# A change to a kernel

A Trainium2 kernel in raw Bass. Each change is traced through the code before it is run; then its result is given, and at the end why.

## The inputs

From the reference program:

~~~python
kernel_name = 'mk_gnn_preln_d2_gnn_r8_0a64fb'
~~~

The reference program's inputs, by name, type and shape:

~~~text
x: float32 [12500, 32]
src: int32 [212500]
dst: int32 [212500]
edge_attr_32: float32 [212500, 32]
edge_attr_4: float32 [212500, 4]
L0_gnn_weight: float32 [32, 32]
L0_gnn_bias: float32 [32]
L1_gnn_W1: float32 [32, 64]
L1_gnn_b1: float32 [64]
L1_gnn_W2: float32 [64, 256]
L1_gnn_b2: float32 [256]
L1_gnn_si_w0: float32 [8, 8]
L1_gnn_si_w1: float32 [8, 8]
~~~

## The kernel

This version passes the check below. Parts that the changes do not touch are left out, as marked.

~~~python
from contextlib import ExitStack
import numpy as np
import concourse.bass as bass
from concourse import mybir
ALU = mybir.AluOpType
ACT = mybir.ActivationFunctionType
F32 = mybir.dt.float32
BF16 = mybir.dt.bfloat16
I32 = mybir.dt.int32
AX = mybir.AxisListType.X
P = 128
N_NODES, N_EDGES = 12500, 212500
FEAT, HID, MUL = 32, 64, 8
BR = 4
BLOCK = P * BR
BLOCKS = -(-N_NODES // BLOCK)
NR = BLOCKS * BR
NODES = P * NR
BR_LOG, BLOCK_LOG = BR.bit_length() - 1, BLOCK.bit_length() - 1
TILES = 8
CHUNK = TILES * P
RING = 4
CHUNKS = -(-N_EDGES // (CHUNK * RING)) * RING
ITERS = CHUNKS // RING
WIN = 68
ACC_W = NODES + WIN
EARLY = 32
EARLY_ITERS = EARLY // RING
A_ITERS = EARLY // 2
A_UNITS = A_ITERS * (RING + 2)
REG_ITERS = ITERS - EARLY_ITERS
# ... lines 32 to 34 left out
EPS = 1e-5
ALPHA, C110, SI_SCALE = 0.25, 1.0 / np.sqrt(3.0), 1.0 / np.sqrt(float(MUL))
HB = 16
HBATCH = CHUNKS * TILES // HB
# ... lines 39 to 44 stand in the diff
    assert CHUNKS % (2 * HB // TILES) == 0 and CHUNKS % 2 == 0
    with ExitStack() as ctx:
        def sb(name, shape, dt=F32):
            return ctx.enter_context(nc.sbuf_tensor(name, shape, dt))
        def sem(name):
            return ctx.enter_context(nc.semaphore(name))
        table1 = nc.dram_tensor("table1", [NODES, FEAT], F32).ap()
# ... lines 52 to 58 stand in the diff
        xc = sb("xc", [P, NR, FEAT])
        hn = sb("hn", [P, NR, FEAT])
        stat = sb("stat", [P, 4, NR])
# ... lines 62 to 68 stand in the diff
        part = sb("part", [P, 1])
        idx = sb("idx", [P, RING, TILES], I32)
        g = sb("g", [P, RING, TILES, FEAT + 1])
        sh = sb("sh", [P, RING, TILES, 4])
        onehot = sb("onehot", [P, 2, TILES, WIN])
        dst_x = sb("dst_x", [P, TILES])
        ef = sb("ef", [P, CHUNK])
        hid = sb("hid", [P, 2, 512])
        q = sb("q", [P, 2, TILES, 48])
        vsh = sb("vsh", [P, TILES, MUL, 3])
        prod_a = sb("prod_a", [P, 2, TILES, 128])
# ... lines 80 to 85 stand in the diff
        b1_s = sb("b1_s", [HID, 1])
        w2_s = sb("w2_s", [P, 4 * MUL * MUL])
        sel_a_s = sb("sel_a_s", [P, FEAT])
        sel_b_s = sb("sel_b_s", [96, FEAT])
        hist = acc_b[:, :].bitcast(BF16)
        T_ALL = CHUNKS * TILES
        o = 0
        dig_p = msg_b[:, :, :, :].rearrange("p b t k -> p (b t k)").bitcast(BF16)[:, 0:T_ALL]
        dig_r, o = hist[:, o:o + T_ALL], o + T_ALL
        oh_p, o = hist[:, o:o + 2 * P * HB].rearrange("p (b j t) -> p b j t", b=2, t=HB), o + 2 * P * HB
        oh_r, o = hist[:, o:o + 2 * NR * HB].rearrange("p (b j t) -> p b j t", b=2, t=HB), o + 2 * NR * HB
        zero_b, o = hist[:, o:o + P], o + P
        early_at = -(-o // 2)
        early = acc_b[:, early_at:early_at + EARLY * TILES * FEAT]
        assert early_at + EARLY * TILES * FEAT <= ACC_W
# ... lines 101 to 106 stand in the diff
        early_src = ef[:, :].bitcast(I32)
        early_digit = flat_b[:, 0:CHUNK].bitcast(I32)
        early_sel = flat_b[:, CHUNK:CHUNK + TILES * NR].rearrange("p (t r) -> p t r", r=NR)
# ... lines 110 to 115 stand in the diff
        later = early_r_all[0:1, 0:2 * later_w].rearrange("a (b c) -> a b c", b=2)
        early_norm = flat_q[:, TILES * (FEAT + 1):TILES * (FEAT + 2)]
        early_mean = flat_q[:, TILES * (FEAT + 2):TILES * (FEAT + 3)]
        early_x = flat_q[:, TILES * (FEAT + 3):TILES * (2 * FEAT + 3)].rearrange("p (t f) -> p t f", f=FEAT)
        src_loaded, dst_loaded, dstc_loaded, x_loaded, par_loaded = (
            sem(n) for n in ("src_loaded", "dst_loaded", "dstc_loaded", "x_loaded", "par_loaded"))
        bounds_done, bounds_out, bounds_in = sem("bounds_done"), sem("bounds_out"), sem("bounds_in")
        iota_done = sem("iota_done")
        hist_ready, hist_used, degrees_done = sem("hist_ready"), sem("hist_used"), sem("degrees_done")
        dve_chain = sem("dve_chain")
        params_clear = sem("params_clear")
        zero_ready, acc_a_clear, weights_scaled = sem("zero_ready"), sem("acc_a_clear"), sem("weights_scaled")
        kept = sem("kept")
        early_src_in, early_digits = sem("early_src_in"), sem("early_digits")
        early_p_ready, early_norm_psum, early_g_ready = (
            sem("early_p_ready"), sem("early_norm_psum"), sem("early_g_ready"))
        table1_ready, table1_out = sem("table1_ready"), sem("table1_out")
        table2_ready, table2_out = sem("table2_ready"), sem("table2_out")
        idx_in = [sem(f"idx_in{j}") for j in range(RING)]
        sh_in = [sem(f"sh_in{j}") for j in range(RING)]
        ef_in = [sem(f"ef_in{j}") for j in range(RING)]
# ... lines 137 to 142 stand in the diff
        prodb_ready, reduced, messages_ready = sem("prodb_ready"), sem("reduced"), sem("messages_ready")
        seg2_done, added2 = sem("seg2_done"), sem("added2")
        turned, turned_used = sem("turned"), sem("turned_used")
        acc_b_clear = sem("acc_b_clear")
        slots_opened = sem("slots_opened")
        root_asked, root_given = sem("root_asked"), sem("root_given")
        x_copied, x_shifted, x_added = (sem(n) for n in ("x_copied", "x_shifted", "x_added"))
        opened = [sem(f"opened{k}") for k in range(2)]
        rows_ready = sem("rows_ready")
        mid_go, mid_chain, fin_go = sem("mid_go"), sem("mid_chain"), sem("fin_go")
        sums_there = sem("sums_there")
        fin_ready, out_ready, out_stored = sem("fin_ready"), sem("out_ready"), sem("out_stored")
        def by_block(dram):
            return dram.rearrange("(b p r) f -> p b r f", p=P, r=BR)
        def blocks_of(tile):
            return tile[:, :, :].rearrange("p (b r) f -> p b r f", r=BR)
        def wait(eng, s, value):
            if not isinstance(value, int) or value > 0:
                eng.wait_ge(s, value)
        def over_iterations(eng, body):
            body(0)
            with eng.Fori(1, ITERS - 1) as i:
                body(i)
            body(ITERS - 1)
        def final_blocks(eng, c):
            return eng.value_load(row_i[0:1, 2, bass.ds(c, 1)], min_val=0, max_val=BLOCKS - 1)
# ... lines 169 to 172 left out
        def other_blocks(eng, done, finish):
            with eng.Fori(eng.snap(done, min_val=0, max_val=BLOCKS - 1), BLOCKS) as b:
# ... lines 175 to 179 left out
        def by_column(staged):
            return staged.rearrange("f (p r) -> f r p", r=BR)
        def block_rows(dram, b):
            return by_block(dram)[:, bass.ds(b, 1), :, :].rearrange("p b r f -> p (b r) f")
        def block_columns(tile, b):
            return tile[:, bass.ds(b * BR, BR), :]
        assert BLOCK <= CHUNK and 2 * BLOCK <= NR * FEAT
        staged1 = ef[0:FEAT + 1, 0:BLOCK]
        flat_hn = hn[:, :, :].rearrange("p r f -> p (r f)")
# ... lines 189 to 195 stand in the diff
        @block.sync
        def _(sp):
            for j in range(RING):
                sp.dma_start(idx[:, j, :], src_chunks[j]).then_inc(idx_in[j], 16)
                if j == 0:
                    sp.dma_start(blocks_of(x), by_block(x_rows)).then_inc(x_loaded, 16)
            sp.dma_start(src_i, src_all).then_inc(src_loaded, 16)
# ... lines 203 to 205 left out
            sp.dma_start(b_l0_s[:, :], b_l0.to_broadcast([P, FEAT])).then_inc(par_loaded, 16)
# ... lines 207 to 209 left out
            sp.wait_ge(params_clear, 1)
            sp.dma_start(w2_s[0:HID + 1, :], w2).then_inc(par_loaded, 16)
            sp.dma_start(sel_a_s[:, :], sel_a).then_inc(par_loaded, 16)
# ... lines 213 to 226 stand in the diff
                sp.dma_start(bounds[k:k + 1, :].rearrange("a (q s) -> (a q) s", s=2), mm_c[:, k, :]).then_inc(bounds_out, 16)
# ... lines 228 to 237 stand in the diff
            for j in range(RING):
                sp.dma_start(ef[32 * j:32 * j + 32, :], edge_t[j]).then_inc(ef_in[j], 16)
            sp.wait_ge(rows_ready, 1)
            blocks2 = counter(sp, "sp_blocks2")
            def store(b):
                sp.wait_ge(out_ready, b + 1)
                sp.dma_start(block_rows(out, b), block_columns(xc, b)).then_inc(out_stored, 16)
            with sp.Fori(0, ITERS - 1) as i:
                final = final_blocks(sp, RING * i + (LOOK - 1))
                for j in range(RING):
# ... lines 248 to 254 stand in the diff
                                 load_from(sh_chunks, c + RING)).then_inc(sh_in[j], 16)
                next_block(sp, blocks2, final, store)
            next_block(sp, blocks2, final_blocks(sp, RING * (ITERS - 1) + (LOOK - 1)), store)
            other_blocks(sp, blocks2, store)
            sp.wait_ge(out_stored, 16 * BLOCKS)
        @block.gpsimd
        def _(pool):
            pool.iota(iota_all[:, :], [[1, P]], base=0, channel_multiplier=0,
# ... lines 263 to 274 stand in the diff
                        ).then_inc(gathered[j], 16)
            def kept_four_before(c, j):
                wait(pool, kept, c - RING + 1)
            def used_in(first_unit, per_iteration, position):
                def free(i):
                    return lambda c, j: pool.wait_ge(
                        onehot1_ready, first_unit + per_iteration * i + position[j] + 3)
                return free
            gather(0, x_rows, 0, kept_four_before)
# ... lines 284 to 296 stand in the diff
            pool.memset(hid[HID:P, :, :], 0.0).then_inc(acc_b_clear, 1)
            pool.wait_ge(acc_b_clear, 2)
            pool.memset(hid[HID:HID + 1, :, :], 1.0).then_inc(acc_b_clear, 1)
            pool.wait_ge(table2_out, 16 * BLOCKS)
            over_iterations(pool, lambda i: gather(
                i, table2, i + ITERS, lambda c, j: wait(pool, d_ready, c - RING + 1)))
        @block.scalar
        def _(act):
# ... lines 305 to 307 left out
            def keep(i):
                for j in range(RING):
                    act.wait_ge(gathered[j], GATH * (i + 1))
                    dest = early[:, bass.ds((RING * i + j) * (TILES * FEAT), TILES * FEAT)]
                    act.activation(dest.rearrange("p (t f) -> p t f", f=FEAT), g[:, j, :, 0:FEAT],
                                   ACT.Copy).then_inc(kept, 1)
            square_root(1)
            with act.Fori(0, EARLY_ITERS - 1) as i:
# ... lines 316 to 318 left out
            act.dma_start(by_block(table1), blocks_of(hn)).then_inc(table1_out, 16)
            keep(EARLY_ITERS - 1)
            def next_sources(e):
                act.wait_ge(early_digits, e + 1)
                row = src_rows[e + 1:e + 2, :] if isinstance(e, int) else src_rows[bass.ds(e + 1, 1), :]
                act.dma_start(early_src, row.to_broadcast([P, CHUNK])).then_inc(early_src_in, 16)
            with act.Fori(0, EARLY - 1) as e:
                next_sources(e)
            def mid_block(b):
                for k in range(2):
                    act.wait_ge(root_asked, 2 * b + (3 + k))
                    act.activation(root[:, 0:BR], stat[:, 1, 0:BR], ACT.Sqrt).then_inc(root_given, 1)
# ... lines 331 to 334 left out
            with act.Fori(A_ITERS, REG_ITERS) as i:
                next_block(act, blocks1, final_blocks(act, RING * i + (EARLY + LOOK)), mid_block)
            other_blocks(act, blocks1, mid_block)
            act.wait_ge(acc_b_clear, 1)
            for n in range(-(-NR // 4)):
                k = min(4, NR - 4 * n)
                act.wait_ge(turned, n + 1)
                dest = acc_b[64:96, bass.ds(4 * n // BR * BLOCK, BLOCK)].rearrange(
                    "f (p r) -> f r p", r=BR)[:, 4 * n % BR:4 * n % BR + k, :]
                act.activation(dest, ps[0:32, S_BANK + n % 2, 0:128 * k].rearrange("f (r p) -> f r p", p=P),
                               ACT.Copy).then_inc(turned_used, 1)
            def relu(i, j, h):
                if isinstance(i, int) and i >= ITERS:
                    return
                act.wait_ge(hidden_psum, 2 * (RING * i + j) + h + 1)
                act.activation(hid[0:HID, h, :], ps[0:HID, H_BANK + h, :], ACT.Relu,
                               bias=b1_s[:, 0:1]).then_inc(hidden_ready, 1)
            def coefs(i, j):
# ... lines 353 to 359 stand in the diff
                    act.activation(q[:, j % 2, t, 8:40], g[:, j, t, 0:FEAT], ACT.Copy, scale=sh[:, j, t, 0:1])
                act.activation(q[:, j % 2, :, 40:48], g[:, j, :, 0:MUL], ACT.Copy).then_inc(coefs_ready, 1)
            def after(i, j, n):
# ... lines 363 to 375 left out
        def _(pe):
            windows = [counter(pe, f"pe_windows{k}") for k in range(2)]
            deg = ps[:, H_BANK, 0:NR]
            pe.wait_ge(zero_ready, 1)
            pe.matmul(deg, zero_b, zero_b[:, 0:NR], start=True, stop=False, skip_group_check=True)
            def count(i):
                for b in range(2):
                    pe.wait_ge(hist_ready, 2 * i + b + 1)
                    for t in range(HB):
                        mm = pe.matmul(deg, oh_p[:, b, :, t], oh_r[:, b, :, t], start=False, stop=False,
                                       skip_group_check=True)
                    mm.then_inc(hist_used, 1)
            with pe.Fori(0, HBATCH // 2) as i:
                count(i)
            pe.matmul(deg, zero_b, zero_b[:, 0:NR], start=False, stop=True,
                      skip_group_check=True).then_inc(degrees_done, 1)
            def segment_sums(oh, lhs, j, b, done, layer):
                groups = [(lhs[0], 0, 0)] if layer == 0 else [(lhs[0], 0, 0), (lhs[1], 128, 1)]
                for rows, col, _ in groups:
                    for t in range(TILES):
                        r = rows(t)
                        m = r.shape[1]
                        mm = pe.matmul(ps[0:m, S_BANK + b, col:col + WIN], r, oh(t),
                                       start=(t == 0), stop=(t == TILES - 1))
                mm.then_inc(done, 1)
            def window_sums(c, lhs, j, b, done, layer):
                span = pe.value_load(row_i[0:1, 1, bass.ds(c, 1)], min_val=0, max_val=NODES)
                with pe.Fori(0, span + 1, WIN):
# ... lines 404 to 406 left out
            def take(n, c, j, b, rows):
                pe.wait_ge(onehot1_ready, n + 1)
                wait(pe, added1, n - 1)
                window_sums(c, [rows], j, b, seg1_done, 0)
            def early_norms(e):
                pe.wait_ge(early_p_ready, e + 1)
                for t in range(TILES):
# ... lines 414 to 419 stand in the diff
                    if is_early:
                        pe.wait_ge(early_g_ready, 2 * i + k + 1)
                        take(n, 2 * i + k, 0, pos % 2, lambda t: early_g[:, t, :])
# ... lines 423 to 433 stand in the diff
                        next_block(pe, blocks1, final_blocks(pe, RING * i + (EARLY + LOOK)), mid_block)
            blocks1 = counter(pe, "pe_blocks1")
            def mid_block(b):
                pe.wait_ge(mid_go, b + 1)
                for r in range(BR):
                    mm = pe.matmul(mid_ps[:, r, :], by_column(staged1)[:, r, :],
# ... lines 440 to 451 stand in the diff
                wait(pe, turned_used, n - 1)
                for r in range(4 * n, min(NR, 4 * n + 4)):
                    k = (r - 4 * n) * P
                    mm = pe.transpose(ps[0:32, S_BANK + n % 2, k:k + P], hn[:, r, :], ident[:, :])
                mm.then_inc(turned, 1)
# ... lines 457 to 459 left out
            def beyond(i, j, h):
                return isinstance(i, int) and i >= ITERS
            def hidden(i, j, h):
# ... lines 463 to 467 left out
                wait(pe, hidden_ready, k - 1)
                pe.matmul(ps[0:HID, H_BANK + h, :], w1_s[32 * j:32 * j + 32, :],
                          ef[32 * j:32 * j + 32, 512 * h:512 * h + 512], start=True, stop=True,
                          tile_position=(32 * j, 0)).then_inc(hidden_psum, 1)
            def weights(i, j, h):
# ... lines 473 to 476 left out
                wait(pe, weights_used, k - 1)
                for t in range(4):
                    mm = pe.matmul(w_ps[h][:, t, :], hid[:, h, P * t:P * t + P], w2_s[:, :], start=True, stop=True)
                mm.then_inc(weights_ready, 1)
            def messages_of(b):
                return [lambda t: prod_a[:, b, t, :], lambda t: msg_b[:, b, t, :]]
            def layer2(i):
                for j in range(RING):
# ... lines 485 to 491 left out
                    wait(pe, added2, c - 1)
# ... lines 493 to 501 left out
            pe.wait_ge(turned_used, -(-NR // 4))
            blocks2 = counter(pe, "pe_blocks2")
            def out_block(b):
                pe.wait_ge(fin_go, b + 1)
                for r in range(BR):
                    pe.matmul(fin_ps[:, r, :], by_column(staged2[0])[:, r, :], sel_a_s[:, :],
                              start=True, stop=False)
                    mm = pe.matmul(fin_ps[:, r, :], by_column(staged2[1])[:, r, :], sel_b_s[:, :],
                                   start=False, stop=True)
                mm.then_inc(fin_ready, 1)
# ... lines 512 to 514 left out
        def _(dve):
# ... lines 516 to 523 left out
            def link(ins):
                chain[0] += 1
                ins.then_inc(dve_chain, 1)
                dve.wait_ge(dve_chain, chain[0])
# ... lines 528 to 530 left out
            def rsqrt(v, y, link=link, number=None):
# ... lines 532 to 539 left out
                link(dve.tensor_tensor(t, y, y, ALU.mult))
                link(dve.tensor_tensor(t, t, v, ALU.mult))
                link(dve.tensor_scalar(t, t, -0.5, 1.5, ALU.mult, ALU.add))
                link(dve.tensor_tensor(y, y, t, ALU.mult))
            def centre(x, xc, hn, link=link, number=None):
                n = x.shape[1]
                total, v = stat[:, 0, 0:n], stat[:, 1, 0:n]
                link(dve.tensor_reduce(total, x, AX, ALU.add))
                link(dve.tensor_scalar(v, total, -1.0 / FEAT, None, ALU.mult))
                link(dve.tensor_tensor(xc, x, v[:, :, None].to_broadcast([P, n, FEAT]), ALU.add))
                link(dve.tensor_tensor(hn, xc, xc, ALU.mult))
                link(dve.tensor_reduce(total, hn, AX, ALU.add))
                link(dve.tensor_scalar(v, total, 1.0 / FEAT, EPS, ALU.mult, ALU.add))
# ... lines 553 to 557 left out
            for iota, m in ((iota_p, P), (iota_r, NR)):
                link(dve.tensor_copy(iota, iota_all[:, 0:m, None].to_broadcast([P, m, HB])))
            dve.wait_ge(x_loaded, 16)
            centre(x[:, :, :], xc[:, :, :], hn[:, :, :])
            dve.wait_ge(src_loaded, 16)
            link(dve.tensor_scalar(src_p, src_i, BR_LOG, P - 1, ALU.logical_shift_right, ALU.bitwise_and))
            link(dve.tensor_scalar(src_b, src_i, BLOCK_LOG, BR_LOG, ALU.logical_shift_right,
# ... lines 565 to 570 stand in the diff
                for b in range(2):
                    n = 2 * i + b
                    wait(dve, hist_used, n - 1)
                    for iota, dig, oh, m in ((iota_p, dig_p, oh_p, P), (iota_r, dig_r, oh_r, NR)):
                        ins = dve.tensor_tensor(oh[:, b, :, :], iota,
                                                dig[:, None, bass.ds(n * HB, HB)].to_broadcast([P, m, HB]),
                                                ALU.is_equal)
                    ins.then_inc(hist_ready, 1)
            count(0)
            with dve.Fori(1, HBATCH // 2) as i:
                count(i)
            dve.wait_ge(degrees_done, 1)
            link(dve.tensor_scalar(stat[:, 1, :], ps[:, H_BANK, 0:NR], 1.0, None, ALU.max))
            rsqrt(stat[:, 1, :], norm_src[:, :])
# ... lines 585 to 590 stand in the diff
            dve.wait_ge(dst_loaded, 16)
            link(dve.tensor_copy(dst_rel[:, :], dst_i))
            dve.memset(acc_a[:, :], 0.0).then_inc(acc_a_clear, 1)
            link(dve.memset(early_g[:, :, FEAT:FEAT + 1], 1.0))
            dve.wait_ge(bounds_in, 32)
            link(dve.tensor_tensor(dst_rel[:, :].rearrange("p (c t) -> p c t", t=TILES),
                                   dst_rel[:, :].rearrange("p (c t) -> p c t", t=TILES),
                                   bound[:, 0, :, None].to_broadcast([P, CHUNKS, TILES]), ALU.subtract))
            link(dve.tensor_copy(row_i[:, 0, :], bound[0:1, 0, :]))
            link(dve.tensor_tensor(row_i[:, 1, :], bound[0:1, 1, :], bound[0:1, 0, :], ALU.subtract))
            link(dve.memset(later, float(NODES - 1)))
            link(dve.tensor_copy(later[:, 0, 0:CHUNKS - 1], bound[0:1, 0, 1:CHUNKS]))
            shift, k = 1, 0
            while shift < CHUNKS:
                link(dve.tensor_tensor(later[:, 1 - k, 0:CHUNKS], later[:, k, 0:CHUNKS],
                                       later[:, k, shift:shift + CHUNKS], ALU.min))
                shift, k = 2 * shift, 1 - k
            link(dve.tensor_copy(row_i[:, 2, :], later[:, k, 0:CHUNKS]))
            link(dve.tensor_scalar(row_i[:, 2, :], row_i[:, 2, :], BLOCK_LOG, None, ALU.logical_shift_right))
            dve.sem_inc(rows_ready, 1)
            def make_onehot(c, b, done):
                dve.tensor_tensor(onehot[:, b, :, :], iota_all[:, None, 0:WIN].to_broadcast([P, TILES, WIN]),
                                  dst_rel[:, bass.ds(c * TILES, TILES)][:, :, None].to_broadcast([P, TILES, WIN]),
                                  ALU.is_equal).then_inc(done, 1)
            def add_sums(at, b, layer, done):
                if layer == 0:
                    parts = [(acc_a, FEAT + 1, 0)]
                else:
                    parts = [(acc_a, P, 0), (acc_b, MW, 128)]
                for acc, m, col in parts:
                    here = acc[0:m, bass.ds(at, WIN)]
                    ins = dve.tensor_tensor(here, here, ps[0:m, S_BANK + b, col:col + WIN], ALU.add)
                ins.then_inc(done, 1)
            def bounds_of(c):
                return (dve.value_load(row_i[0:1, 0, bass.ds(c, 1)], min_val=0, max_val=NODES - 1),
                        dve.value_load(row_i[0:1, 1, bass.ds(c, 1)], min_val=0, max_val=NODES))
# ... lines 627 to 629 left out
            def more_windows(c, b, base, span, layer):
                with dve.If(span > WIN - 1):
                    dve.reg_add(copied, copied, 1)
                    dve.tensor_copy(dst_x[:, :], dst_rel[:, bass.ds(c * TILES, TILES)]).then_inc(x_copied, 1)
                    with dve.Fori(WIN, span + 1, WIN) as off:
# ... lines 635 to 637 left out
                        dve.tensor_scalar(dst_x[:, :], dst_x[:, :], -float(WIN), None, ALU.add).then_inc(x_shifted, 1)
                        dve.wait_ge(x_shifted, n)
                        dve.tensor_tensor(onehot[:, b, :, :], iota_all[:, None, 0:WIN].to_broadcast([P, TILES, WIN]),
                                          dst_x[:, :, None].to_broadcast([P, TILES, WIN]),
                                          ALU.is_equal).then_inc(opened[layer], 1)
                        wait_sums(layer)
# ... lines 644 to 649 stand in the diff
                                  ALU.bitwise_and).then_inc(early_digits, 1)
                dve.wait_ge(early_digits, e + 1)
                dve.tensor_scalar(early_p, early_digit, part[:, 0:1], None,
                                  ALU.is_equal).then_inc(early_p_ready, 1)
                dve.tensor_tensor(early_r, iota_all[:, None, 0:NR].to_broadcast([P, TILES, NR]),
                                  dig_r[:, bass.ds(e * TILES, TILES)][:, :, None].to_broadcast([P, TILES, NR]),
                                  ALU.is_equal).then_inc(early_r_ready, 1)
                dve.wait_ge(kept, EARLY)
                dve.tensor_copy(early_x, early[:, bass.ds(e * (TILES * FEAT), TILES * FEAT)].rearrange(
                    "p (t f) -> p t f", f=FEAT)).then_inc(early_chain, 1)
                dve.wait_ge(early_chain, EARLY_LINKS * e + 1)
                dve.tensor_reduce(early_mean, early_x, AX, ALU.add).then_inc(early_chain, 1)
                dve.wait_ge(early_chain, EARLY_LINKS * e + 2)
                dve.tensor_scalar(early_mean, early_mean, -1.0 / FEAT, None, ALU.mult).then_inc(early_chain, 1)
                dve.wait_ge(early_chain, EARLY_LINKS * e + 3)
                dve.tensor_tensor(early_x, early_x, early_mean[:, :, None].to_broadcast([P, TILES, FEAT]),
                                  ALU.add).then_inc(early_chain, 1)
            def early_rows(e):
                dve.wait_ge(early_norm_psum, e + 1)
                dve.wait_ge(early_r_ready, e + 1)
                for b in range(2):
                    half = slice(4 * b, 4 * b + 4)
                    ins = dve.tensor_tensor(early_sel[:, half, :], early_r[:, half, :],
                                            ps[:, W_BANK + b, 0:4 * NR].rearrange("p (t r) -> p t r", r=NR), ALU.mult)
                ins.then_inc(early_chain, 1)
                dve.wait_ge(early_chain, EARLY_LINKS * e + 5)
                dve.tensor_reduce(early_norm, early_sel, AX, ALU.add).then_inc(early_chain, 1)
                dve.wait_ge(early_chain, EARLY_LINKS * e + 6)
                dve.scalar_tensor_tensor(
                    out=early_g[:, :, 0:FEAT],
                    in0=early_x,
                    scalar=0.0, in1=early_norm[:, :, None].to_broadcast([P, TILES, FEAT]),
                    op0=ALU.max, op1=ALU.mult).then_inc(early_g_ready, 1)
            def take(n, c, b):
                base, span = bounds_of(c)
                wait_sums(0)
                wait(dve, added1, n)
# ... lines 687 to 689 left out
            def beside_early(i):
                for pos, (is_early, k) in enumerate(UNITS):
                    nxt_i, nxt_pos = (i, pos + 1) if pos + 1 < len(UNITS) else (i + 1, 0)
                    nxt_early, nxt_k = UNITS[nxt_pos]
                    if nxt_early:
                        early_onehots(2 * i + nxt_k)
                    make_onehot(2 * i + nxt_k if nxt_early else RING * nxt_i + (EARLY + nxt_k),
# ... lines 697 to 707 stand in the diff
                    take(n, RING * i + (EARLY + j), j % 2)
                    if j == LOOK:
                        def block_of_sums(b):
                            dve.wait_ge(added1, n + 1)
                            dve.sem_inc(sums_there, 1)
                            mid_block(b)
                        next_block(dve, blocks1, final, block_of_sums)
            early_r_ready, early_chain = sem("early_r_ready"), sem("early_chain")
            blocks1 = counter(dve, "dve_blocks1")
            def mid_block(b):
                step = [0]
                def link(ins):
                    step[0] += 1
                    ins.then_inc(mid_chain, 1)
                    dve.wait_ge(mid_chain, b * MID_LINKS + step[0])
                dve.tensor_copy(staged1, acc_a[0:FEAT + 1, bass.ds(b * BLOCK, BLOCK)]).then_inc(mid_go, 1)
                x_b, hn_b = block_columns(x, b), block_columns(hn, b)
                xc_b, new_x, squares = (xc[:, k * BR:(k + 1) * BR, :] for k in range(3))
                v, y = stat[:, 1, 0:BR], stat[:, 3, 0:BR]
# ... lines 727 to 729 left out
                link(dve.tensor_tensor(xc_b, mid_ps[:, :, 0:FEAT], y[:, :, None].to_broadcast([P, BR, FEAT]), ALU.mult))
                link(dve.tensor_tensor(xc_b, xc_b, b_l0_s[:, None, :].to_broadcast([P, BR, FEAT]), ALU.add))
                dve.scalar_tensor_tensor(out=new_x, in0=xc_b, scalar=0.0, in1=x_b, op0=ALU.max, op1=ALU.add)
                link(dve.scalar_tensor_tensor(out=x_b, in0=xc_b, scalar=0.0, in1=x_b, op0=ALU.max, op1=ALU.add))
                centre(new_x, xc_b, squares, link, 2 * b + 4)
                y = stat[:, 2, 0:BR, None].to_broadcast([P, BR, MUL])
                link(dve.scalar_tensor_tensor(out=hn_b[:, :, 0:MUL], in0=xc_b[:, :, 0:MUL], scalar=0.0, in1=y,
                                              op0=ALU.max, op1=ALU.mult))
                for m in range(3):
                    link(dve.scalar_tensor_tensor(
                        out=hn_b[:, :, MUL + MUL * m:MUL + MUL * m + MUL], in0=xc_b[:, :, MUL + m:FEAT:3],
# ... lines 741 to 747 stand in the diff
            dve.wait_ge(par_loaded, 16 * N_PARAMS)
            dve.wait_ge(table1_out, 16)
            with dve.Fori(A_ITERS, REG_ITERS - 1) as i:
                alone(i)
            alone(REG_ITERS - 1)
            dve.wait_ge(added1, CHUNKS)
            other_blocks(dve, blocks1, mid_block)
            link(dve.memset(acc_a[:, :], 0.0))
            link(dve.tensor_scalar(w2_s[:, 0:64], w2_s[:, 0:64], float(ALPHA * C110), None, ALU.mult))
            link(dve.tensor_scalar(w2_s[:, 64:256], w2_s[:, 64:256], float(ALPHA), None, ALU.mult))
            dve.tensor_scalar(sel_b_s[64:96, :], sel_b_s[64:96, :], float(SI_SCALE), None,
                              ALU.mult).then_inc(weights_scaled, 1)
            def d_coefs(i, j):
# ... lines 761 to 764 left out
                dve.tensor_tensor(vsh[:, :, :, :], g[:, j, :, MUL:FEAT].rearrange("p t (m i) -> p t i m", m=3),
                                  sh[:, j, :, None, 1:4].to_broadcast([P, TILES, MUL, 3]),
                                  ALU.mult).then_inc(vsh_ready, 1)
                dve.wait_ge(vsh_ready, c + 1)
                dve.tensor_reduce(q[:, b, :, 0:MUL], vsh[:, :, :, :], AX, ALU.add).then_inc(d_ready, 1)
            onehot2_ready = sem("onehot2_ready")
            def products(c, j, h):
# ... lines 772 to 781 left out
                dve.tensor_tensor(
                    prod_b[:, h, :, 3, :].rearrange("p t (i o) -> p t i o", o=MUL),
                    w[:, :, 192:256].rearrange("p t (i o) -> p t i o", o=MUL),
                    qt[:, :, 40:48, None].to_broadcast([P, 4, MUL, MUL]), ALU.mult).then_inc(prodb_ready, 1)
                if h == 0:
                    dve.wait_ge(d_ready, c + 1)
                dve.tensor_tensor(
                    prod_a[:, b, 4 * h:4 * h + 4, :].rearrange("p t (k o) -> p t k o", o=MUL),
                    w[:, :, 0:128].rearrange("p t (k o) -> p t k o", o=MUL),
                    qt[:, :, 0:16, None].to_broadcast([P, 4, 16, MUL]), ALU.mult).then_inc(weights_used, 1)
                dve.wait_ge(prodb_ready, k + 1)
                dve.tensor_reduce(
                    msg_b[:, b, 4 * h:4 * h + 4, 0:32].rearrange("p t (g o) -> p t g o", o=MUL),
                    prod_b[:, h, :, :, :].rearrange("p t g (i o) -> p t g o i", o=MUL),
                    AX, ALU.add).then_inc(reduced, 1)
            def finish_messages(c, j):
                b = j % 2
                dve.wait_ge(reduced, 2 * c + 2)
                dve.tensor_tensor(
                    msg_b[:, b, :, 32:56].rearrange("p t (m o) -> p t m o", m=3),
                    msg_b[:, b, :, None, 24:32].to_broadcast([P, TILES, 3, MUL]),
                    sh[:, j, :, 1:4, None].to_broadcast([P, TILES, 3, MUL]), ALU.mult).then_inc(messages_ready, 1)
            def join_sums(c, b, base, span):
                wait_sums(1)
                wait(dve, added2, c)
# ... lines 807 to 809 left out
            def layer2(i):
                for j in range(RING):
                    c = RING * i + j
                    b = j % 2
                    first = isinstance(c, int) and c == 0
# ... lines 815 to 834 left out
            def stage(b):
                dve.tensor_copy(staged2[0], acc_a[:, bass.ds(b * BLOCK, BLOCK)])
                dve.tensor_copy(staged2[1], acc_b[0:96, bass.ds(b * BLOCK, BLOCK)]).then_inc(fin_go, 1)
            def out_block(b):
                dve.wait_ge(fin_ready, b + 1)
                dve.tensor_tensor(block_columns(xc, b), block_columns(x, b), fin_ps, ALU.add).then_inc(out_ready, 1)
            d_coefs(0, 0)
            products(0, 0, 0)
            dve.wait_ge(turned_used, -(-NR // 4))
            over_iterations(dve, layer2)
            join_sums(CHUNKS - 1, (CHUNKS - 1) % 2, *bounds_of(CHUNKS - 1))
            dve.wait_ge(added2, CHUNKS)
# ... lines 847 to 859 left out
def kernel(x, src, dst, edge_attr_32, edge_attr_4, L0_gnn_weight, L0_gnn_bias, L1_gnn_W1, L1_gnn_b1,
# ... lines 861 to 873 left out
    mm = MUL * MUL
# ... lines 875 to 908 left out
~~~

## The check

Each version is built for the chip and then run in the instruction-level simulator with its race detector on. The run must end, and the outputs must be finite and agree with the reference within bounds. A version can fail by a data race, a semaphore race, a deadlock, NaN or inf, wrong values, a read of memory that it has not written, or a refusal by the build. The simulator fills memory that was never written with NaN and refuses most reads of bytes that still belong to an earlier tile. The race detector takes semaphore waits and drains, with what follows from them, as order. Queue order serves between TensorE's matmuls and transposes, except in the row-tile case below; on another engine it does not order a compute instruction's write after an earlier compute instruction's read, whatever the distance. It also counts as data races, when nothing orders them, two engines on one PSUM bank and 32-partition quadrant, reads included; two matmuls from different row tiles of one tiling mode into one bank and quadrant; and two Pool instructions in which different Q7 cores both read or both write the same 16 partitions, the cores being counted from each operand's start partition. A wait on an engine's compute instruction covers its earlier compute instructions. Most reads of SBUF or PSUM bytes last written under another tensor's name are refused, padding included.

## Change 1, to the kernel above

~~~diff
--- before.py
+++ after.py
@@ -39,6 +39,12 @@
 EARLY_LINKS = 6
 MID_LINKS = 24
 MW = 56
+GROUP = 16
+GROUP_LOG = GROUP.bit_length() - 1
+GROUPS = -(-NODES // (P * GROUP))
+TAKEN = TILES - 1
+MADE = TAKEN
+M_UNITS = REG_ITERS * RING
 def gnn_program(nc, x_rows, src_all, src_chunks, src_rows, dst_all, dst_chunks, edge_t, sh_chunks,
                 w_l0, b_l0, w1, b1, w2, skip_w, sel_a, sel_b, ident_in, out):
     assert EARLY % RING == 0 and REG_ITERS > A_ITERS + 1
@@ -52,7 +58,7 @@
         table2 = nc.dram_tensor("table2", [NODES, FEAT], F32).ap()
         bounds = nc.dram_tensor("bounds", [2, CHUNKS], F32).ap()
         ps = ctx.enter_context(nc.psum_tensor("ps", [P, 8, 512], F32))
-        W_BANK, H_BANK, S_BANK = 0, 4, 6
+        W_BANK, R_BANK, H_BANK, S_BANK = 0, 2, 4, 6
         acc_a = sb("acc_a", [P, ACC_W])
         acc_b = sb("acc_b", [P, ACC_W])
         x = sb("x", [P, NR, FEAT])
@@ -62,7 +68,6 @@
         norm_src = sb("norm_src", [P, NR])
         root = sb("root", [P, NR])
         dst_rel = sb("dst_rel", [P, CHUNKS * TILES])
-        bound = sb("bound", [P, 2, CHUNKS])
         row_i = sb("row_i", [1, 3, CHUNKS], I32)
         mm_c = sb("mm_c", [CHUNKS // 2, 2, 2])
         iota_all = sb("iota_all", [P, P])
@@ -80,6 +85,9 @@
         prod_b = sb("prod_b", [P, 2, 4, 4, 64])
         msg_b = sb("msg_b", [P, 2, TILES, MW])
         ident = sb("ident", [P, P])
+        split_s = sb("split_s", [P, 2, GROUPS, GROUP * FEAT], BF16)
+        low = sb("low", [P, CHUNKS])
+        first = sb("first", [P, GROUPS])
         w_l0_s = sb("w_l0_s", [FEAT + 1, FEAT + 1])
         b_l0_s = sb("b_l0_s", [P, FEAT])
         w1_s = sb("w1_s", [P, HID])
@@ -101,6 +109,15 @@
         iotas = prod_a[:, :, :, :].rearrange("p b t k -> p (b t k)").bitcast(BF16)
         iota_p = iotas[:, 0:P * HB].rearrange("p (j t) -> p j t", t=HB)
         iota_r = iotas[:, P * HB:(P + NR) * HB].rearrange("p (j t) -> p j t", t=HB)
+        after_mid = 3 * BR * FEAT
+        split = [split_s[:, 0, :, :], split_s[:, 1, :, :],
+                 xc[:, :, :].rearrange("p r f -> p (r f)")[:, after_mid:after_mid + GROUPS * GROUP * FEAT // 2].bitcast(
+                     BF16).rearrange("p (k w) -> p k w", k=GROUPS)]
+        after_split = after_mid + GROUPS * GROUP * FEAT // 2
+        bound = xc[:, :, :].rearrange("p r f -> p (r f)")[:, after_split:after_split + 2 * CHUNKS].rearrange(
+            "p (k c) -> p k c", k=2)
+        assert after_split + 2 * CHUNKS <= NR * FEAT
+        low_i = acc_a[:, 5 * T_ALL:5 * T_ALL + CHUNKS].bitcast(I32)
         dst_i, src_i, src_p, src_b, src_r = (acc_a[:, k * T_ALL:(k + 1) * T_ALL].bitcast(I32) for k in range(5))
         flat_b = prod_b[:, :, :, :, :].rearrange("p h t g k -> p (h t g k)")
         dst_c = flat_b[0:CHUNKS // 2, 0:2 * CHUNK].bitcast(I32).rearrange("q (s e) -> q s e", s=2)
@@ -110,6 +127,17 @@
         early_p = hid[:, :, :].rearrange("p b e -> p (b e)")
         early_r_all = msg_b[:, :, :, :].rearrange("p b t k -> p (b t k)")
         early_r = early_r_all[:, 0:TILES * NR].rearrange("p (t r) -> p t r", r=NR)
+        whole = acc_b[:, T_ALL // 2:T_ALL // 2 + GROUPS * GROUP * FEAT].rearrange("p (k w) -> p k w", k=GROUPS)
+        assert T_ALL // 2 + GROUPS * GROUP * FEAT <= early_at
+        flat_a = prod_a[:, :, :, :].rearrange("p b t k -> p (b t k)")
+        o = GROUPS * P
+        source = flat_a[:, 0:o].bitcast(BF16).rearrange("p (b k e) -> p b k e", b=2, e=P)
+        chosen = flat_a[:, o:o + FEAT * GROUP].rearrange("p (f b) -> p f b", b=GROUP)
+        o += FEAT * GROUP
+        keys = flat_a[:, o:o + RING * P].bitcast(I32).rearrange("p (j e) -> p j e", e=P)
+        o += RING * P
+        key = flat_a[:, o:o + P].bitcast(I32)
+        assert o + P <= 2 * TILES * P
         flat_q = q[:, :, :, :].rearrange("p b t k -> p (b t k)")
         early_g = flat_q[:, 0:TILES * (FEAT + 1)].rearrange("p (t f) -> p t f", f=FEAT + 1)
         later_w = 2 * CHUNKS
@@ -137,6 +165,10 @@
         gathered = [sem(f"gathered{j}") for j in range(RING)]
         onehot1_ready, seg1_done, added1 = sem("onehot1_ready"), sem("seg1_done"), sem("added1")
         mid_ready = sem("mid_ready")
+        keys_in = [sem(f"keys_in{j}") for j in range(RING)]
+        key_ready, source_ready, rows_psum, chosen_ready, row_made = (
+            sem(n) for n in ("key_ready", "source_ready", "rows_psum", "chosen_ready", "row_made"))
+        whole_clear, whole_in, split_ready = sem("whole_clear"), sem("whole_in"), sem("split_ready")
         hidden_psum, hidden_ready = sem("hidden_psum"), sem("hidden_ready")
         weights_ready, weights_used = sem("weights_ready"), sem("weights_used")
         coefs_ready, vsh_ready, d_ready = sem("coefs_ready"), sem("vsh_ready"), sem("d_ready")
@@ -189,7 +221,11 @@
         staged2 = [flat_hn[:, 0:BLOCK], flat_hn[0:96, BLOCK:2 * BLOCK]]
         mid_ps = ps[:, W_BANK, 0:BR * (FEAT + 1)].rearrange("p (r f) -> p r f", f=FEAT + 1)
         fin_ps = ps[:, S_BANK, 256:256 + BR * FEAT].rearrange("p (r f) -> p r f", f=FEAT)
-        GATH = 16 * TILES
+        GATH, GATH1 = 16 * TILES, 16 * TAKEN
+        def landed1(i):
+            return GATH1 * i + (GATH * EARLY_ITERS + GATH1)
+        def landed2(i):
+            return GATH * i + (GATH * EARLY_ITERS + GATH1 * REG_ITERS + GATH)
         w_ps = [ps[:, W_BANK + 2 * b:W_BANK + 2 * b + 2, :].rearrange("p b (u w) -> p (b u) w", w=256)
                 for b in range(2)]
         block = ctx.enter_context(nc.Block())
@@ -213,14 +249,23 @@
             sp.dma_start(sel_b_s[0:64, :], sel_b).then_inc(par_loaded, 16)
             sp.dma_start(sel_b_s[64:96, :], skip_w).then_inc(par_loaded, 16)
             sp.dma_start(ident[:, :], ident_in).then_inc(par_loaded, 16)
-            def load1(i):
+            def load0(i):
                 for j in range(RING):
                     sp.wait_ge(gathered[j], GATH * (i + 1))
                     sp.dma_start(idx[:, j, :], load_from(src_chunks, RING * i + RING + j)).then_inc(idx_in[j], 16)
+            def load_key(c, j):
+                row = src_rows[c:c + 1, MADE * P:] if isinstance(c, int) else src_rows[bass.ds(c, 1), MADE * P:]
+                sp.dma_start(keys[:, j, :], row.to_broadcast([P, P])).then_inc(keys_in[j], 16)
+            def load1(i):
+                for j in range(RING):
+                    sp.wait_ge(gathered[j], landed1(i))
+                    sp.dma_start(idx[:, j, :], load_from(src_chunks, RING * i + (EARLY + RING + j))).then_inc(idx_in[j], 16)
+                    sp.wait_ge(key_ready, RING * i + (j + 1))
+                    load_key(RING * i + (EARLY + RING + j), j)
             def load_from(dram, c):
                 return dram[c] if isinstance(c, int) else dram[bass.ds(c, 1)].rearrange("a p k -> (a p) k")
             with sp.Fori(0, EARLY_ITERS - 1) as i:
-                load1(i)
+                load0(i)
             sp.dma_start(early_src, src_rows[0:1, :].to_broadcast([P, CHUNK])).then_inc(early_src_in, 16)
             sp.wait_ge(bounds_done, 2)
             for k in range(2):
@@ -228,10 +273,20 @@
             sp.wait_ge(bounds_out, 32)
             for k in range(2):
                 sp.dma_start(bound[:, k, :], bounds[k:k + 1, :].to_broadcast([P, CHUNKS])).then_inc(bounds_in, 16)
-            with sp.Fori(EARLY_ITERS - 1, ITERS - 1) as i:
+            sp.wait_ge(whole_clear, 1)
+            for j in range(RING):
+                load_key(EARLY + j, j)
+            load0(EARLY_ITERS - 1)
+            sp.wait_ge(table1_out, 16)
+            full = GROUPS - 1
+            sp.dma_start(whole[:, 0:full, :], table1[0:full * P * GROUP, :].rearrange(
+                "(k p b) f -> p k (b f)", p=P, b=GROUP)).then_inc(whole_in, 16)
+            sp.dma_start(whole[0:(NODES - full * P * GROUP) // GROUP, full, :], table1[full * P * GROUP:, :].rearrange(
+                "(p b) f -> p (b f)", b=GROUP)).then_inc(whole_in, 16)
+            with sp.Fori(0, REG_ITERS - 1) as i:
                 load1(i)
             for j in range(RING):
-                sp.wait_ge(gathered[j], GATH * ITERS)
+                sp.wait_ge(gathered[j], landed1(REG_ITERS - 1))
                 sp.dma_start(idx[:, j, :], src_chunks[j]).then_inc(idx_in[j], 16)
                 sp.dma_start(sh[:, j, :, :], sh_chunks[j].rearrange("p (t d) -> p t d", d=4)).then_inc(sh_in[j], 16)
             sp.wait_ge(mid_ready, BLOCKS)
@@ -248,7 +303,7 @@
                     c = RING * i + j
                     sp.wait_ge(hidden_psum, 2 * c + 2)
                     sp.dma_start(ef[32 * j:32 * j + 32, :], load_from(edge_t, c + RING)).then_inc(ef_in[j], 16)
-                    sp.wait_ge(gathered[j], GATH * (i + ITERS + 1))
+                    sp.wait_ge(gathered[j], landed2(i))
                     sp.dma_start(idx[:, j, :], load_from(src_chunks, c + RING)).then_inc(idx_in[j], 16)
                     sp.wait_ge(messages_ready, c + 1)
                     sp.dma_start(sh[:, j, :, :].rearrange("p t d -> p (t d)"),
@@ -263,12 +318,12 @@
                       allow_small_or_imprecise_dtypes=True).then_inc(iota_done, 1)
             pool.iota(part[:, :], [[1, 1]], base=0, channel_multiplier=1,
                       allow_small_or_imprecise_dtypes=True).then_inc(iota_done, 1)
-            def gather(i, table, iteration, free):
+            def gather(i, table, iteration, free, tiles=TILES):
                 for j in range(RING):
                     pool.wait_ge(idx_in[j], 16 * (iteration + 1))
                     free(RING * i + j, j)
                     pool.sem_inc(slots_opened, 1)
-                    for t in range(TILES):
+                    for t in range(tiles):
                         pool.indirect_dma_start(
                             out=g[:, j, t, 0:FEAT], out_offset=None, in_=table,
                             in_offset=bass.IndirectOffsetOnAxis(ap=idx[:, j, t:t + 1], axis=0),
@@ -284,13 +339,13 @@
             with pool.Fori(1, EARLY_ITERS) as i:
                 gather(i, x_rows, i, kept_four_before)
             pool.wait_ge(table1_out, 16)
-            gather(EARLY_ITERS, table1, EARLY_ITERS, kept_four_before)
+            gather(EARLY_ITERS, table1, EARLY_ITERS, kept_four_before, TAKEN)
             beside = used_in(0, len(UNITS), [UNITS.index((0, j)) for j in range(RING)])
             alone = used_in(A_UNITS, RING, range(RING))
             with pool.Fori(0, A_ITERS) as i:
-                gather(i, table1, i + (EARLY_ITERS + 1), beside(i))
+                gather(i, table1, i + (EARLY_ITERS + 1), beside(i), TAKEN)
             with pool.Fori(0, REG_ITERS - A_ITERS - 1) as i:
-                gather(i, table1, i + (EARLY_ITERS + 1 + A_ITERS), alone(i))
+                gather(i, table1, i + (EARLY_ITERS + 1 + A_ITERS), alone(i), TAKEN)
             pool.wait_ge(added1, A_UNITS)
             pool.memset(acc_b[:, :], 0.0).then_inc(acc_b_clear, 1)
             pool.wait_ge(acc_b_clear, 1)
@@ -353,7 +408,7 @@
                 if isinstance(i, int) and i >= ITERS:
                     return
                 c = RING * i + j
-                act.wait_ge(gathered[j], GATH * (i + ITERS + 1))
+                act.wait_ge(gathered[j], landed2(i))
                 act.wait_ge(sh_in[j], 16 * (i + 1))
                 wait(act, weights_used, 2 * c - 2)
                 for t in range(TILES):
@@ -414,6 +469,16 @@
                     mm = pe.matmul(ps[:, W_BANK + t // 4, NR * (t % 4):NR * (t % 4 + 1)],
                                    early_p[:, P * t:P * (t + 1)], norm_src[:, :], start=True, stop=True)
                 mm.then_inc(early_norm_psum, 1)
+            def source_rows(m, j):
+                if isinstance(m, int) and m >= M_UNITS:
+                    return
+                pe.wait_ge(source_ready, m + 1)
+                wait(pe, row_made, m - 1)
+                for k in range(GROUPS):
+                    for n in range(3):
+                        mm = pe.matmul(ps[:, R_BANK + j % 2, :], source[:, j % 2, k, :], split[n][:, k, :],
+                                       start=(k == 0 and n == 0), stop=(k == GROUPS - 1 and n == 2))
+                mm.then_inc(rows_psum, 1)
             def beside_early(i):
                 for pos, (is_early, k) in enumerate(UNITS):
                     n = len(UNITS) * i + pos
@@ -423,11 +488,15 @@
                     else:
                         if UNITS[(pos + 1) % len(UNITS)][0]:
                             early_norms(2 * i + UNITS[pos + 1][1])
-                        pe.wait_ge(gathered[k], GATH * (i + (EARLY_ITERS + 1)))
+                        source_rows(RING * i + (k + 1), k + 1)
+                        pe.wait_ge(gathered[k], landed1(i))
+                        pe.wait_ge(row_made, RING * i + (k + 1))
                         take(n, RING * i + (EARLY + k), k, pos % 2, lambda t: g[:, k, t, :])
             def alone(i):
                 for j in range(RING):
-                    pe.wait_ge(gathered[j], GATH * (i + (EARLY_ITERS + 1)))
+                    source_rows(RING * i + (j + 1), j + 1)
+                    pe.wait_ge(gathered[j], landed1(i))
+                    pe.wait_ge(row_made, RING * i + (j + 1))
                     take(RING * i + (A_UNITS - RING * A_ITERS + j), RING * i + (EARLY + j), j, j % 2,
                          lambda t: g[:, j, t, :])
                     if j == LOOK:
@@ -440,12 +509,15 @@
                                    w_l0_s[:, :], start=True, stop=True)
                 mm.then_inc(mid_ready, 1)
             pe.wait_ge(acc_a_clear, 1)
+            pe.wait_ge(split_ready, 1)
+            source_rows(0, 0)
             beside_early(0)
             with pe.Fori(1, A_ITERS) as i:
                 beside_early(i)
             pe.wait_ge(par_loaded, 16 * N_PARAMS)
-            with pe.Fori(A_ITERS, REG_ITERS) as i:
+            with pe.Fori(A_ITERS, REG_ITERS - 1) as i:
                 alone(i)
+            alone(REG_ITERS - 1)
             other_blocks(pe, blocks1, mid_block)
             pe.wait_ge(table2_ready, BLOCKS)
             for n in range(-(-NR // 4)):
@@ -565,6 +637,11 @@
                                    ALU.logical_shift_left))
             link(dve.scalar_tensor_tensor(out=src_r, in0=src_i, scalar=BR - 1, in1=src_b,
                                           op0=ALU.bitwise_and, op1=ALU.bitwise_or))
+            link(dve.tensor_scalar(low_i, src_i.rearrange("p (c t) -> p c t", t=TILES)[:, :, MADE],
+                                   GROUP - 1, None, ALU.bitwise_and))
+            link(dve.tensor_copy(low[:, :], low_i))
+            for k in range(GROUPS):
+                link(dve.tensor_scalar(first[:, k:k + 1], part[:, :], float(P * k), None, ALU.add))
             link(dve.tensor_copy(dig_p, src_p))
             link(dve.tensor_copy(dig_r, src_r))
             def count(i):
@@ -585,6 +662,7 @@
             link(dve.tensor_tensor(norm_src[:, :], norm_src[:, :], stat[:, 2, :], ALU.mult))
             dve.scalar_tensor_tensor(out=hn[:, :, :], in0=xc[:, :, :], scalar=0.0, in1=rows(norm_src[:, :], FEAT),
                                      op0=ALU.max, op1=ALU.mult).then_inc(table1_ready, 1)
+            dve.memset(whole[:, GROUPS - 1, :], 0.0).then_inc(whole_clear, 1)
             dve.wait_ge(dstc_loaded, 16)
             dve.tensor_reduce(mm_c[:, 0, :], dst_c, AX, ALU.min).then_inc(bounds_done, 1)
             dve.tensor_reduce(mm_c[:, 1, :], dst_c, AX, ALU.max).then_inc(bounds_done, 1)
@@ -644,6 +722,32 @@
                         at = nc.s_assert_within(base + off, min_val=0, max_val=NODES - 1)
                         add_sums(at, b, layer, x_added)
                         dve.wait_ge(x_added, n)
+            def make_source(m, j):
+                if isinstance(m, int) and m >= M_UNITS:
+                    return
+                j = j % RING
+                dve.wait_ge(keys_in[j], 4 * m + (16 - 4 * j))
+                wait(dve, source_ready, m)
+                dve.tensor_scalar(key, keys[:, j, :], GROUP_LOG, None, ALU.logical_shift_right).then_inc(key_ready, 1)
+                dve.wait_ge(key_ready, m + 1)
+                dve.tensor_tensor(source[:, j % 2, :, :], key[:, None, :].to_broadcast([P, GROUPS, P]),
+                                  first[:, :, None].to_broadcast([P, GROUPS, P]),
+                                  ALU.is_equal).then_inc(source_ready, 1)
+            def choose(m, j, c):
+                if isinstance(m, int) and m >= M_UNITS:
+                    return
+                j = j % RING
+                dve.wait_ge(rows_psum, m + 1)
+                dve.scalar_tensor_tensor(
+                    out=chosen.rearrange("p f b -> p b f"),
+                    in0=iota_all[:, 0:GROUP, None].to_broadcast([P, GROUP, FEAT]), scalar=low[:, bass.ds(c, 1)],
+                    in1=ps[:, R_BANK + j % 2, :].rearrange("p (b f) -> p b f", f=FEAT),
+                    op0=ALU.is_equal, op1=ALU.mult).then_inc(chosen_ready, 1)
+                dve.wait_ge(chosen_ready, m + 1)
+                dve.tensor_reduce(g[:, j, MADE, 0:FEAT], chosen, AX, ALU.add).then_inc(row_made, 1)
+            def next_rows(i, j):
+                make_source(RING * i + (j + 2), j + 2)
+                choose(RING * i + (j + 1), j + 1, RING * i + (EARLY + j + 1))
             def early_onehots(e):
                 dve.wait_ge(early_src_in, 16 * (e + 1))
                 dve.tensor_scalar(early_digit, early_src, BR_LOG, P - 1, ALU.logical_shift_right,
@@ -697,11 +801,14 @@
                                 1 - pos % 2, onehot1_ready)
                     if is_early:
                         early_rows(2 * i + k)
+                    else:
+                        next_rows(i, k)
                     take(len(UNITS) * i + pos, 2 * i + k if is_early else RING * i + (EARLY + k), pos % 2)
             def alone(i):
                 for j in range(RING):
                     if not (isinstance(i, int) and j == RING - 1):
                         make_onehot(RING * i + (EARLY + j + 1), 1 - j % 2, onehot1_ready)
+                    next_rows(i, j)
                     if j == LOOK:
                         final = final_blocks(dve, RING * i + (EARLY + LOOK))
                     n = RING * i + (A_UNITS - RING * A_ITERS + j)
@@ -741,7 +848,15 @@
                         scalar=0.0, in1=y, op0=ALU.max, op1=ALU.mult))
                 dve.sem_inc(table2_ready, 1)
                 assert step[0] == MID_LINKS, step[0]
+            dve.wait_ge(whole_in, 32)
+            link(dve.tensor_copy(split[0], whole))
+            link(dve.tensor_tensor(whole, whole, split[0], ALU.subtract))
+            link(dve.tensor_copy(split[1], whole))
+            dve.tensor_tensor(split[2], whole, split[1], ALU.subtract).then_inc(split_ready, 1)
             make_onehot(EARLY, 0, onehot1_ready)
+            make_source(0, 0)
+            make_source(1, 1)
+            choose(0, 0, EARLY)
             beside_early(0)
             with dve.Fori(1, A_ITERS) as i:
                 beside_early(i)
~~~

### Trace

1. The diff, in order.
- Constants: GROUPS = ceil(12800/2048) = 7, TAKEN = MADE = 7, M_UNITS = 44*4 = 176.
- R_BANK = 2 (banks 2 and 3). The `bound` tile goes; `split_s`, `low` and `first` are added.
- Views: `split[2]` and `bound` in xc, `low_i` in acc_a, `whole` in acc_b, and `source`, `chosen`, `keys`, `key` in prod_a.
- New semaphores `keys_in`, `key_ready`, `source_ready`, `rows_psum`, `chosen_ready`, `row_made`, `whole_*`, `split_ready`; new thresholds `landed1` and `landed2`.
- SP: `load0`, `load_key`, the new `load1`, and the DMAs into `whole`.
- Pool: table1 gathers take seven tiles. ACT: the `coefs` threshold. PE: `source_rows`, `row_made` waits, and the last `alone` peeled.
- DVE: `low`, `first`, the `whole` memset, `make_source`, `choose`, `next_rows`, the splitting, and a prologue with `choose(0, 0, EARLY)`.

2. Space. In bytes per partition: acc_a+acc_b 102944; x, xc, hn 38400; stat 1600; norm_src+root 800; dst_rel 6656; row_i 2496; mm_c 16; iota_all 512; part 4; idx 128; g 4224; sh 512; onehot 4352; dst_x 32; ef 4096; hid 4096; q 3072; vsh 768; prod_a 8192; prod_b 8192; msg_b 3584; ident 512; split_s 14336; low 832; first 28; the w, b and sel tiles 1800. The sum is 212184. The Trainium skill's SBUF page leaves 224 − 16, about 208 KiB. Rounding each tile to 32 bytes adds 168, for 212352, which fits.

3. Views. `whole` is acc_b floats 832..4416, and early_at = 9088/2 = 4544. `dig_r` ends at 832 and stays intact. In prod_a: source 0..896, chosen 896..1408, keys 1408..1920, key 1920..2048, exactly full. In xc: mid_block uses 0..384, split[2] 384..2176, bound 2176..2592 of 3200. `low_i` is 8320..8528 of acc_a. No overlap among live views.

4. Does `whole` land on bytes that are still read? It covers oh_p and most of oh_r. The memset follows `dve.wait_ge(degrees_done, 1)`, and the DMAs follow `sp.wait_ge(whole_clear, 1)`. The PE reads are therefore finished. The last group takes 512/16 = 32 partitions, and the memset supplies zeros to the other 96, so no NaN reaches the matmul.

5. Values. Row = k*2048 + p*16 + b, key = src >> 4 = 128k + p, and `first` = p + 128k. The one-hot reaches 895 and such integers up to 256 are not an issue, since the comparison is of values held in int32/fp32; only 0 or 1 goes to bf16. Three bf16 pieces recover fp32 almost exactly. `low` selects b. Tile 7 is columns 896..1023 of src_rows, the same order that early_p uses (`early_p[:, P * t:P * (t + 1)]`). Values agree.

6. Thresholds. `landed1(0)` = 1024+112 = 1136; `landed1(43)` = 1024+112*44 = 5952; `landed2(0)` = 5952+128 = 6080. `load1(0)` loads chunk 36+j and `load1(42)` loads 204+j, so the last is 207. For `keys_in`, m=0, j=0 waits for 16; m=5, j=1 waits for 20+12 = 32; m=175, j=3 waits for 704 = 16*44. All match the increments.

7. PSUM reuse. `source_rows(m)` writes bank 2+m%2 after `wait(pe, row_made, m - 1)`, so choose(m-2) has read it. The early norms use banks 0 and 1, as mid_ps uses 0. No bank collision.

8. Source and key reuse. make_source(m) writes source[m%2] after choose(m-2) waited for rows_psum >= m-1. `key` is protected by `wait(dve, source_ready, m)`. keys[j] is reloaded only after key_ready >= 4i+j+1. These hold.

9. Does anything order choose(m)'s write of `chosen` after the reduce of m-1? In the middle, make_source(m+1) sits between them and its `key_ready` wait names a DVE instruction issued after that reduce, so it is covered. At the tail, i=43, j=2, make_source(176) returns at once. Then choose(175) waits for rows_psum >= 176, and the PE behind that needs only row_made >= 174. The reduce of 174 posts 175. The `added1` wait in take is for the previous unit. A block processed at j == LOOK between them would cover it, and LOOK's value is left out. This one is likely but rests on an unseen line.

10. Who else touches g[:, j, 7, :]? The first new write is in the DVE prologue: `choose(0, 0, EARLY)` ends in `dve.tensor_reduce(g[:, j, MADE, 0:FEAT], ...)`, slot 0, tile 7. The previous contents of that slot are early chunk 28, gathered in iteration 7. ACT reads them in `keep(EARLY_ITERS - 1)`: `act.activation(dest..., g[:, j, :, 0:FEAT], ACT.Copy).then_inc(kept, 1)`, which raises kept to 29.

11. Does DVE know of that read? `dve.wait_ge(kept, EARLY)` stands in `early_onehots`, first reached inside beside_early(0), after the prologue. Before choose(0), DVE waits for bounds_in, whole_in, keys_in[0], keys_in[1] and rows_psum.
- whole_in: SP waits for whole_clear, gathered[j] >= 1024 and table1_out >= 16. The gathered wait orders the DMA write of tile 7, but not ACT's read. table1_out belongs to a DMA that ACT issues before `keep(EARLY_ITERS - 1)`, so it says nothing about that keep.
- rows_psum: PE waits for acc_a_clear, split_ready and source_ready, all from DVE.
- keys_in: SP waits only for whole_clear and its own earlier waits.
No path carries kept >= 29.

12. Pool does respect it: gather(EARLY_ITERS, ...) waits through `kept_four_before`, c−3 = 29 for c = 32. That guards tiles 0..6 now that `tiles` is TAKEN, and tile 7 changed writer from Pool's DMA to DVE without that wait. So ACT's read of g[:, 0, 7, 0:32] and DVE's write of it are unordered. In time ACT probably finishes first, but between these two engines the detector takes as order only waits and drains, with what follows from them.

13. Later writes of that row: choose(4) writes slot 0 again after DVE has waited for seg1_done of unit (0,0), so the PE read is closed. The fault is at the start of the phase.

14. Deadlock check: SP's load0(7) needs whole_clear and bounds, which depend on neither the table1 gathers nor PE's layer sums. PE source_rows(m+1) precedes take(m), and DVE issues make_source(m+2) and choose(m+1) before waiting for sums m. No cycle.

15. Weighing: sizes, counts and values hold. The write of g tile 7 by choose(0) against ACT's last keep is unordered on every schedule and comes first; the `chosen` reuse at the tail is a second possible race. The forecast is a data race reported on `g`.

Verdict before the run: it fails with a data race (chance of passing: 7 in 100).

### Result

The version failed with a data race.

~~~text
RaceCondition: Single-core race (core 0)
WRITE(g) without proper synchronization with prior op READ(g) which is Activation instruction #32, but this WRITE is only synchronized with Activation instructions through #30.
Prior Instruction I-1432 : ACT Activation wait:S[gathered0]>=1024 out=[dt.float32@acc_b_set+11712:[[12868, 128], [1, 256]]] in=[dt.float32@g_set:[[1056, 128], [33, 8], [1, 32]], 0, 1, 0] func=ActivationFunctionType.Copy  update:S[kept]++1
[cut]
~~~

## Trying a fix

Steps 10 to 12 found it. The unordered READ is I-1432, in `keep(EARLY_ITERS - 1)`, waiting for `gathered0` 1024. The message, cut at its end, syncs the WRITE through Activation #30, not #32. The prologue needs `kept`; step 9's tail reuse of `chosen` needs `row_made`.

~~~diff
--- before.py
+++ after.py
@@ -739,4 +739,5 @@
                 j = j % RING
                 dve.wait_ge(rows_psum, m + 1)
+                wait(dve, row_made, m)
                 dve.scalar_tensor_tensor(
                     out=chosen.rearrange("p f b -> p b f"),
@@ -857,4 +858,5 @@
             make_source(0, 0)
             make_source(1, 1)
+            dve.wait_ge(kept, EARLY)
             choose(0, 0, EARLY)
             beside_early(0)
~~~

With `kept` at 32, ACT has read all four slots before `choose` writes any of them. Those copies need only the early gathers and `table1_ready`, which DVE has already signalled, so no cycle arises. Before `choose(m)` exactly m reductions have posted `row_made`, so the second wait is reachable and closes the tail of `chosen`. No space is added. The remaining risk is another race hidden by the first, perhaps on left-out lines. Chance of passing: 82 in 100.

The patched version passed the check.

The run confirms the patched version in the check; it was not run on a chip. The `kept` wait cures the race on `g`; asking 32 also puts `choose(0)` after the keeps of slots 1 to 3, where its own slot needs only 29. That step 9's tail "needs `row_made`" is a guess at left-out lines; before m = 175 `key_ready` already covers it. "Need only the early gathers" also rests on unprinted ACT lines.

## Why change 1 failed

By the check's text semaphore waits and drains, with what follows from them, make order, and a slot's new writer must be ordered after its earlier reader. Before the change Pool's gather wrote tile 7 behind `kept_four_before`; `TAKEN` leaves that guard on tiles 0 to 6.

On a chip the engines are equally unordered, by the Trainium skill's architecture page. ACT likely finishes first, since DVE still awaits `whole_in` and splits the table; whether data is ever damaged is not run.

The trace in hindsight. The forecast was right, by the true cause; steps 10 to 12 decided it. Recounted, 212184 bytes plus 168 of rounding, 4544, 6080 and 704 all hold.

Step 9's second suspicion, the reuse of `chosen` at `choose(175)`, rests on left-out lines: `LOOK`, and the part of `take` where `more_windows` may add waits. The patched version adds a wait there, so its pass does not tell whether the tail was a race. That pass does settle space, the thresholds, the three-piece split and the absence of deadlock for the check.

To carry over. When part of a buffer's slot passes from one engine's writer to another's, list the earlier reads that the old writer's waits covered and check that the new writer's first write, the prologue call included, is ordered after each of them.
